# A change to a kernel

A Trainium2 kernel in raw Bass for eight cores. Each change is traced through the code before it is run; then its result is given, and at the end why.

## The inputs

From the reference program:

~~~python
kernel_name = 'mk_sandwich_d1_jaxref_2048_765626'
def setup_inputs(seed: int = 0):
    np.random.seed(seed)
    _w = jnp.asarray
    def _L0_attn_setup():
        import jax, jax.numpy as jnp
        import numpy as np
        D_MODEL = 2048
        N_HEADS = 16
        HEAD_DIM = D_MODEL // N_HEADS
        B, T = (2, 2048)
        key = jax.random.key(seed)
        ks = jax.random.split(key, 9)
        s = 0.02
        x = jax.random.normal(ks[0], (B, T, D_MODEL), dtype=jnp.float32)
        Wq = jax.random.normal(ks[1], (N_HEADS, D_MODEL, HEAD_DIM), dtype=jnp.float32) * s
        bq = jax.random.normal(ks[2], (N_HEADS, HEAD_DIM), dtype=jnp.float32) * s
        Wk = jax.random.normal(ks[3], (N_HEADS, D_MODEL, HEAD_DIM), dtype=jnp.float32) * s
        bk = jax.random.normal(ks[4], (N_HEADS, HEAD_DIM), dtype=jnp.float32) * s
        Wv = jax.random.normal(ks[5], (N_HEADS, D_MODEL, HEAD_DIM), dtype=jnp.float32) * s
        bv = jax.random.normal(ks[6], (N_HEADS, HEAD_DIM), dtype=jnp.float32) * s
        Wo = jax.random.normal(ks[7], (D_MODEL, D_MODEL), dtype=jnp.float32) * s
        bo = jax.random.normal(ks[8], (D_MODEL,), dtype=jnp.float32) * s
        return {'x': x, 'Wq': Wq, 'bq': bq, 'Wk': Wk, 'bk': bk, 'Wv': Wv, 'bv': bv, 'Wo': Wo, 'bo': bo}
    _L0_attn_in = _L0_attn_setup()
    def _L0_ffn_setup():
        import jax, jax.numpy as jnp
        import numpy as np
        EPS = 1e-07
        def per_token_quant_int8(x, eps=EPS):
            absmax = jnp.max(jnp.abs(x), axis=-1, keepdims=True)
            scale = jnp.maximum(absmax, eps) / 127.0
            q = jnp.clip(jnp.round(x / scale), -128, 127).astype(jnp.int8)
            return (q, scale)
        key = jax.random.key(seed)
        k1, k2, k3, k4 = jax.random.split(key, 4)
        B, S, IN, OUT = (4, 4096, 2048, 2048)
        x = jax.random.normal(k1, (B, S, IN), dtype=jnp.float32)
        weight = jax.random.randint(k2, (OUT, IN), -127, 128, dtype=jnp.int32).astype(jnp.int8)
        w_scale = jax.random.uniform(k3, (OUT, 1), dtype=jnp.float32) * 0.01 + 0.0001
        bias = jax.random.normal(k4, (OUT,), dtype=jnp.float32)
        return {'x': x, 'weight': weight, 'w_scale': w_scale, 'bias': bias}
    _L0_ffn_in = _L0_ffn_setup()
    _d = {
        "L0_attn_x": _L0_attn_in["x"],
        "L0_attn_Wq": _L0_attn_in["Wq"],
        "L0_attn_bq": _L0_attn_in["bq"],
        "L0_attn_Wk": _L0_attn_in["Wk"],
        "L0_attn_bk": _L0_attn_in["bk"],
        "L0_attn_Wv": _L0_attn_in["Wv"],
        "L0_attn_bv": _L0_attn_in["bv"],
        "L0_attn_Wo": _L0_attn_in["Wo"],
        "L0_attn_bo": _L0_attn_in["bo"],
        "L0_ffn_weight": _L0_ffn_in["weight"],
        "L0_ffn_w_scale": _L0_ffn_in["w_scale"],
        "L0_ffn_bias": _L0_ffn_in["bias"],
    }
    _x0 = _d["L0_attn_x"]
    _d["L0_attn_x"] = jax.random.normal(jax.random.fold_in(jax.random.key(seed), 1), (4, 4096, 2048), dtype=_x0.dtype)
    del _x0
    return _d
~~~

## The kernel

This version passes the check below. Parts that the changes do not touch are left out, as marked.

~~~python
import contextlib
import numpy as np
import ml_dtypes
import concourse.bass as bass
import concourse.mybir as mybir
from concourse.bass_utils import run_bass_kernel_spmd
F32 = mybir.dt.float32
BF16 = mybir.dt.bfloat16
I8 = mybir.dt.int8
ALU = mybir.AluOpType
AF = mybir.ActivationFunctionType
AX = mybir.AxisListType
LN_EPS = 1e-5
Q_EPS = 1e-7
ROUND = 12582912.0
T, C, H, D = 4096, 2048, 16, 128
NT = T // 128
KC = C // 128
NG = 4
SCALE = float(D) ** -0.5
LAG = 3
END = 10
RP = 16
SB = 10
V2_AT = 10
class Plan:
# ... lines 27 to 31 left out
        self.NQ = sum(n for _, n in queries)
# ... lines 33 to 40 left out
        self.N = len(self.steps)
# ... lines 42 to 55 left out
        self.NB = sum(self.ends)
# ... lines 57 to 80 left out
        last = LAG + 6
# ... lines 82 to 108 left out
        self.kq_end = [1 + self.job_no[("kq", h, self.NJ - 1)] for h in range(H)]
# ... lines 110 to 118 left out
    def bound_due(self, g):
        for h in (g // self.N + 1, g // self.N):
            i = g - (h - 1) * self.N
            if 1 <= h < H and i in self.bound_at:
                return h, self.bound_at[i]
        return None
    def comb_due(self, g):
        for h in (g // self.N, g // self.N - 1):
            i = g - h * self.N
            if 0 <= h < H and i in self.comb_at:
                return h, self.comb_at.index(i)
        return None
    def split_due(self, g):
        for h in (g // self.N, g // self.N - 1):
            i = g - h * self.N
            if 0 <= h < H and i in self.split_at:
                return h, self.split_at.index(i)
        return None
    def copy_due(self, g):
        for h in (g // self.N, g // self.N - 1):
            i = g - h * self.N - LAG
            if self.copies and 0 <= h < H and i in self.first[1:]:
                return h, self.first.index(i) - 1
        return None
    def bounded_before(self, h, j):
        kind = self.jobs[j][0]
        before = [(g, i) for g in (h - 1, h) for i in self.bounds
                  if g >= 0 and self.bounds[i][0] == kind and (g, i) < (h, j)]
        return max(before) if before else None
    def xt(self, t, kc):
        a, n = next((a, n) for a, n in self.chunks if a <= t < a + n)
        return a * 128 * KC + kc * n * 128 + (t - a) * 128
    def frees(self, lo, hi):
        of = [j for j, (kind, c) in enumerate(self.jobs)
              for a, n in [(self.queries if kind == "q" else self.chunks)[c]]
              for x, m in self.chunks if x <= a < x + m
              if x * 128 * KC < hi and (x + m) * 128 * KC > lo]
        return max(of) if of else None
EVEN = [(0, 3), (3, 3), (6, 3), (9, 4), (13, 4), (17, 4)]
PLANS = [
# ... lines 159 to 169 left out
NKM = max(p.NK for p in PLANS)
NQM = max(p.NQ for p in PLANS)
NCM = max(p.NC for p in PLANS)
KQ = max(p.NK + p.NQ for p in PLANS) * 128
SEMS = (["id_in", "const_in", "cst", "wqk0", "wqk1"]
        + ["wv%d%d" % (s, k) for s in range(2) for k in range(4)] + ["bv%d" % g for g in range(NG)]
        + ["x_in%d" % i for i in range(3)]
        + ["bn_a", "ve_a", "sd_a", "rs_a", "nm_a", "ln_a", "tp_mm", "tp_ev"]
        + ["job_mm", "job_ev"] + ["vs%d" % i for i in range(4)] + ["vl0", "vl1"]
        + ["sq_ok", "misc_mm", "misc_rd", "kr_ok", "km_ok", "bt_ok", "pw_ok", "negb_ok"]
        + ["s_mm", "exp_ok", "mask_ok", "pv_mm", "den_mm", "hi_ok", "lo_ok", "rec_ok", "yc_ok", "y_ev"]
        + ["ys%d" % i for i in range(4)]
        + ["wo%d" % i for i in range(4)] + ["w8%d" % i for i in range(4)]
        + ["cw_in", "cf_in", "bo_in", "bo_a", "bo_ok", "yj0", "yj1", "xc0", "xc1", "xc2", "xc3"]
        + ["o_mm", "bn_o", "bn_c", "bn_l", "ag_a", "ag_c", "mv_c", "ve_c", "sd_c", "rs_c", "nm_c",
           "ln2", "x1_ok", "ln3", "am_ok", "sc_ok", "rc_ok", "qt_ok", "qn_ok", "qx0", "qx1",
           "f_mm", "f_ev", "fb_ok", "ln4", "res_ok", "tl_f", "tl_b", "ln5", "tl_ok",
           "out0", "out1", "out2", "out3", "out_l"])
class Seen:
    def __init__(self, eng, sems):
        self.eng, self.sems, self.top = eng, sems, {}
    def wait_ge(self, name, value):
        if value > self.top.get(name, 0):
            self.top[name] = value
            self.eng.wait_ge(self.sems[name], value)
def build_nc():
# ... lines 196 to 198 left out
    def dram(name, shape, dtype, kind=None):
        return (nc.dram_tensor(name, shape, dtype, kind=kind) if kind else
                nc.dram_tensor(name, shape, dtype)).ap()
# ... lines 202 to 210 left out
    wsc_b = dram("wsc_b", [128, C], F32, "ExternalInput")
    fbias_b = dram("fbias_b", [128, C], F32, "ExternalInput")
# ... lines 213 to 217 left out
    with contextlib.ExitStack() as top:
        S = {k: top.enter_context(nc.semaphore(k)) for k in SEMS}
        base = 8448
        area = base + 2 * KC * T
        KB = 1024
        def at(name, shape, dtype, off):
            return nc.alloc_sbuf_tensor_at(name, shape, dtype, offset=off)
        xT = at("xT", [128, KC * T], BF16, base)
        small = area
# ... lines 227 to 229 left out
        ones = at("ones", [128, 128], BF16, small + 768)
        sel2 = at("sel2", [128, 128], BF16, small + 1024)
        sel4 = at("sel4", [128, 128], BF16, small + 1280)
        bqk = at("bqk", [128, 2 * H], F32, small + 1536)
        bn6 = at("bn6", [128, 4, 6], F32, small + 1664)
        mv = at("mv", [128, 2], F32, small + 1760)
        c_ve = at("c_ve", [128, 1], F32, small + 1792)
        c_sd = at("c_sd", [128, 1], F32, small + 1824)
        c_rs = at("c_rs", [128, 4], F32, small + 1856)
        c_nm = at("c_nm", [128, 4], F32, small + 1888)
        kr = at("kr", [128, 2], F32, small + 1920)
        kq4 = at("kq4", [128, 4], F32, small + 1952)
        km1 = at("km1", [128, 1], F32, small + 1984)
# ... lines 243 to 254 left out
        eps = at("eps", [128, 1], F32, small + 2464)
        A = area + 3 * KB
# ... lines 257 to 268 left out
        hi = at("hi", [128, 512], BF16, A + 48 * KB)
        lo = at("lo", [128, 512], BF16, A + 49 * KB)
        P = at("P", [128, RP, 512], BF16, A + 50 * KB)
        rb = at("rb", [128, 512], F32, A + 66 * KB)
        even = PLANS[0].NK * 256
        ysb = [at("ysb%d" % p, [128, 512], F32, A + 8 * KB * p + even) for p in range(2)]
        x1 = [at("x1_0", [128, C], F32, A), at("x1_1", [128, C], F32, A + 8 * KB),
              at("x1_2", [128, C], F32, A + 24 * KB), at("x1_3", [128, C], F32, A + 56 * KB)]
        wrk = at("wrk", [128, C], F32, A + 16 * KB)
        yj = at("yj", [128, 2, H, 128], BF16, A + 32 * KB)
        bohl = at("bohl", [128, C], BF16, A + 40 * KB)
        qn = at("qn", [128, C], BF16, A + 44 * KB)
        fo = at("fo", [128, C], F32, A + 48 * KB)
        qx0 = at("qx0", [128, KC, 128], BF16, A + 64 * KB)
# ... lines 283 to 285 left out
        wsc = at("wsc", [128, C], F32, A + 68 * KB)
        fb = at("fb", [128, C], F32, A + 76 * KB)
        bof = at("bof", [128, C], F32, A + 68 * KB)
        ob = [at("ob0", [128, C], F32, A + 68 * KB), at("ob1", [128, C], F32, A + 76 * KB)]
        bn_o = [at("bno%d" % j, [128, 4, 6], F32, area + 2688 + 96 * j) for j in range(2)]
        bhi = at("bhi", [128, C], BF16, A + 44 * KB)
        with nc.psum_tensor("tp", [128, 4, 1024], BF16) as tp:
            pass
        ps = top.enter_context(nc.psum_tensor("ps", [128, 8, 512], F32))
        S_BANK, Y_BANK, DEN, MISC, JOB = 0, 2, 4, 5, 6
        def xt_cols(pl, t0, n, kc):
            o = pl.xt(t0, kc)
            return xT[:, o:o + n * 128]
        def xt_half(pl, t, u):
            n = (pl.xt(t, 1) - pl.xt(t, 0)) // 128
            o = pl.xt(t, 8 * u)
            first = next(a for a, m in pl.chunks if a <= t < a + m)
            o -= (t - first) * 128
            return xT[:, o:o + 8 * n * 128].rearrange("p (k n) -> p k n", n=n * 128)[
                :, :, (t - first) * 128:(t - first) * 128 + 128]
        def k_cols(pl, h, a, n):
            return kq[h % 2][:, a * 128:(a + n) * 128]
        def q_cols(pl, h, a, n):
            o = (pl.NK + a - pl.q0) * 128
            return kq[h % 2][:, o:o + n * 128]
        def wo_cols(n, kc):
            o = (7 - n) * KC * 512 + kc * 512
            return xT[:, o:o + 512]
        def w8_cols(n, kc):
            o = (3 - n) * KC * 512 + kc * 512
            return xT[:, o:o + 512]
        def qx(pl, j):
            return qx1[j - pl.NQ + 2] if j >= pl.NQ - 2 else qx0
        def ffn(pl, j):
            return fo1 if j == pl.NQ - 2 else fo
        def tile_order(pl):
            order = []
            for j in range(2, pl.NQ):
                order += [("o", j), ("f", j - 2)]
            return order + [("f", pl.NQ - 2), ("f", pl.NQ - 1)]
        def sync_program(sp, pl):
            w = Seen(sp, S)
            NK, NQ, NC, N = pl.NK, pl.NQ, pl.NC, pl.N
            def load_y(j):
                c = next(c for c, (a, m) in enumerate(pl.queries) if j < a - pl.q0 + m)
                if j >= 2:
                    w.wait_ge("o_mm", 4 * (j - 1))
                else:
                    w.wait_ge("s_mm", (H - 1) * N)
                for i in range(4):
                    w.wait_ge("ys%d" % i, 16 * len(range(i, (H - 1) * NC + c + 1, 4)))
                sp.dma_start(out=yj[:, j % 2, :, :], in_=yt_h[j, :, :, :]
                             ).then_inc(S["yj%d" % (j % 2)], 16)
            def load_xc(j):
                if j >= 4:
                    w.wait_ge("out%d" % (j % 4), 16 * (j // 4))
                if j == 0:
                    w.wait_ge("y_ev", H * NC - 1)
                t = pl.q0 + j
                sp.dma_start(out=x1[j % 4][:, :], in_=x_seq[t * 128:(t + 1) * 128, :]
                             ).then_inc(S["xc%d" % (j % 4)], 16)
            def transpose(j):
                w.wait_ge("qn_ok", j + 1)
                if j >= NQ - 2:
                    w.wait_ge("o_mm", 4 * NQ)
                elif j >= 1:
                    w.wait_ge("f_mm", 4 * j)
                else:
                    w.wait_ge("y_ev", H * NC)
                sp.dma_start_transpose(out=qx(pl, j)[:, :, :], in_=qn[:, :]
                                       ).then_inc(S["qx%d" % (j % 2)], 16)
            def load_x(t):
                if t >= 3:
                    w.wait_ge("ln_a", t - 2)
                sp.dma_start(out=xin[:, t % 3, :], in_=x_seq[t * 128:(t + 1) * 128, :]
                             ).then_inc(S["x_in%d" % (t % 3)], 16)
            def store_v(g, t):
                n = pl.v_no[(g, t)]
                w.wait_ge("job_ev", pl.job_no[("v", g, t)] + 1)
                sp.dma_start(out=v_g[g, t * 128:(t + 1) * 128, :], in_=vst[:, n % 4, :]
                             ).then_inc(S["vs%d" % (n % 4)], 16)
            def load_bv(g):
                sp.dma_start(out=bvb[:, g * 512:(g + 1) * 512], in_=bv_b[:, g * 512:(g + 1) * 512]
                             ).then_inc(S["bv%d" % g], 16)
# ... lines 370 to 393 left out
            for h in range(H):
                if h >= 1 and h + 1 < H:
                    load_v(sp, w, pl, h + 1)
                if h == H - 2:
                    w.wait_ge("job_mm", pl.kq_end[H - 2])
                    sp.dma_start(out=bof[0:1, :], in_=bo_row).then_inc(S["bo_in"], 16)
                    sp.dma_start(out=bof[32:33, :], in_=bo_row).then_inc(S["bo_in"], 16)
                for c, (a, m) in enumerate(pl.queries):
                    n = h * pl.NC + c
                    if h == H - 1 and c == NC - 1:
                        load_xc(0)
                        load_y(2)
                    w.wait_ge("y_ev", n + 1)
                    sp.dma_start(
                        out=yt_h[a - pl.q0:a - pl.q0 + m, :, h, :].rearrange("t d q -> d t q"),
                        in_=yT[:, n % 4, 0:m * 128].rearrange("d (t q) -> d t q", q=128)
                        ).then_inc(S["ys%d" % (n % 4)], 16)
                    if h == H - 1 and c == 0:
                        load_y(0)
                        load_y(1)
            w.wait_ge("pv_mm", H * N)
            load_xc(1)
            for i in range(4):
                w.wait_ge("ys%d" % i, 16 * len(range(i, H * NC, 4)))
            load_xc(2)
            w.wait_ge("den_mm", H * pl.NB)
            load_xc(3)
            w.wait_ge("ln2", 1)
            sp.dma_start(out=wsc[:, :], in_=wsc_b).then_inc(S["cw_in"], 16)
            for j in range(1, NQ):
                if j + 2 < NQ:
                    load_y(j + 2)
                transpose(j - 1)
                if j == 1:
                    w.wait_ge("ln2", 2)
                    sp.dma_start(out=fb[:, :], in_=fbias_b).then_inc(S["cf_in"], 16)
                if j == NQ - 1:
                    transpose(j)
                if j >= 2:
                    store_out(sp, w, j - 2)
                if 2 <= j < NQ - 2:
                    load_xc(j + 2)
            store_out(sp, w, NQ - 2)
            for n in range(4):
                w.wait_ge("tl_ok", n + 1)
                sp.dma_start(out=out_t[(NQ - 1) * 128:NQ * 128, n * 512:(n + 1) * 512],
                             in_=x1[(NQ - 1) % 4][:, n * 512:(n + 1) * 512]
# ... lines 441 to 444 left out
        def load_v(sp, w, pl, h):
            g, p = h // 4, h % 2
            last = max(pl.v_no[(g, t)] for t in range(pl.NK))
            for i in range(4):
                w.wait_ge("vs%d" % i, 16 * len(range(i, last + 1, 4)))
            if h < 2:
                w.wait_ge("job_mm", pl.v_end[2])
            else:
                w.wait_ge("pv_mm", (h - 1) * pl.N)
            sp.dma_start(out=v_sb[p][:, 0:pl.NK, :],
                         in_=v_g[g, 0:pl.NK * 128, (h % 4) * 128:(h % 4) * 128 + 128]
                         .rearrange("(t p) d -> p t d", p=128)).then_inc(S["vl%d" % p], 16)
        def store_out(sp, w, j):
            w.wait_ge("res_ok", j + 1)
            sp.dma_start(out=out_t[j * 128:(j + 1) * 128, :], in_=x1[j % 4][:, :]
                         ).then_inc(S["out%d" % (j % 4)], 16)
        def gpsimd_program(g, pl):
            w = Seen(g, S)
            NC, N = pl.NC, pl.N
            def load_wv(grp, k):
                s = grp % 2
                g.dma_start(out=wv[s][:, 4 * k:4 * k + 4, :],
                            in_=wv_p[grp, :, k * 2048:(k + 1) * 2048]
                            ).then_inc(S["wv%d%d" % (s, k)], 16)
            def load_wqk(h):
                p = 0 if h == 0 else (h - 1) % 2
                if h == 1:
                    w.wait_ge("job_mm", pl.kq_end[0])
                if h == 2:
                    w.wait_ge("job_ev", pl.v_end[3])
                    for i in range(4):
                        w.wait_ge("vs%d" % i, 16 * len(range(i, NG * pl.NK, 4)))
                if h >= 3:
                    w.wait_ge("job_mm", pl.kq_end[h - 2])
                g.dma_start(out=wqk[p][:, 0, :, :], in_=wq_p[h, :, :]).then_inc(S["wqk%d" % p], 16)
                g.dma_start(out=wqk[p][:, 1, :, :], in_=wk_p[h, :, :]).then_inc(S["wqk%d" % p], 16)
# ... lines 481 to 557 left out
        def tensor_program(pe, pl):
            w = Seen(pe, S)
            NK, NQ, NJ, NC, N = pl.NK, pl.NQ, pl.NJ, pl.NC, pl.N
            def transposes(t):
                w.wait_ge("ln_a", t + 1)
                for u in (2 * t, 2 * t + 1):
                    if u >= 4:
                        w.wait_ge("tp_ev", u - 3)
                    for k in range(8):
                        kc = (u % 2) * 8 + k
                        mm = pe.transpose(tp[:, u % 4, k * 128:(k + 1) * 128],
                                          xln[:, t % 2, kc * 128:(kc + 1) * 128], ident[:, :])
                    mm.then_inc(S["tp_mm"], 1)
            def open_job(job):
                if job >= 2:
                    w.wait_ge("job_ev", job - 1)
                return JOB + job % 2
            def v_job(grp, t):
                b = open_job(pl.job_no[("v", grp, t)])
                w.wait_ge("tp_ev", 2 * t + 2)
                for kc in range(KC):
                    w.wait_ge("wv%d%d" % (grp % 2, kc // 4), 16 * (grp // 2 + 1))
                    mm = pe.matmul(ps[:, b, :], xt_cols(pl, t, 1, kc), wv[grp % 2][:, kc, :],
                                   start=(kc == 0), stop=(kc == KC - 1))
                mm.then_inc(S["job_mm"], 1)
# ... lines 583 to 596 left out
            def open_misc(*use):
                if pl.misc[use] >= 1:
                    w.wait_ge("misc_rd", pl.misc[use])
# ... lines 600 to 614 left out
            def scores(s):
                h, i = s // N, s % N
                c, v, kt, q0, _ = pl.steps[i]
                a, n = pl.queries[c]
                if v == 0:
                    j = max(pl.job_of[("q", c)], pl.last_k)
                    w.wait_ge("job_ev", pl.job_no[("kq", h, j)] + 1)
                if s >= 2:
                    w.wait_ge("exp_ok", s - 1)
                pe.matmul(ps[:, S_BANK + s % 2, q0 * 128:n * 128], k_cols(pl, h, kt, 1),
                          q_cols(pl, h, a + q0, n - q0), start=True, stop=True
                          ).then_inc(S["s_mm"], 1)
# ... lines 627 to 655 left out
            def combine(h, c):
                sel = sel1 if pl.groups[c] == 1 else sel4
                m = 128 * pl.queries[c][1]
                w.wait_ge("lo_ok", h * NC + c + 1)
                open_misc("comb", h, c)
                pe.matmul(ps[:, MISC, 0:m], sel[:, :], hi[:, 0:m], start=True, stop=False)
                pe.matmul(ps[:, MISC, 0:m], sel[:, :], lo[:, 0:m], start=False, stop=True
                          ).then_inc(S["misc_mm"], 1)
# ... lines 664 to 721 left out
            for kind, j in tile_order(pl):
                if kind == "o":
# ... lines 724 to 726 left out
                    else:
                        w.wait_ge("ln2", j)
                    for n in range(4):
                        if j == 2 and n == 2:
# ... lines 731 to 733 left out
                        for hc in range(H):
                            mm = pe.matmul(ps[:, n, :], yj[:, j % 2, hc, :], wo_cols(n, hc),
                                           start=False, stop=(hc == H - 1))
                        mm.then_inc(S["o_mm"], 1)
                else:
                    w.wait_ge("qx%d" % (j % 2), 16 * (j // 2 + 1))
                    if j == 0:
                        w.wait_ge("lo_ok", H * NC)
                        w.wait_ge("misc_rd", len(pl.misc))
                        w.wait_ge("job_ev", pl.kq_end[H - 1] + 8)
                    if j == NQ - 1:
                        w.wait_ge("ln2", NQ)
                    for n in range(4):
                        w.wait_ge("w8%d" % n, 16)
# ... lines 748 to 752 left out
                                           start=(kc == 0), stop=(kc == KC - 1))
                        mm.then_inc(S["f_mm"], 1)
        def scalar_program(a, pl):
            w = Seen(a, S)
            NK, NQ, NC, N = pl.NK, pl.NQ, pl.NC, pl.N
            for t in range(NK):
                w.wait_ge("ve_a", t + 1)
                if t >= 1:
                    w.wait_ge("rs_a", t)
                a.activation(c_sd[:, :], c_ve[:, :], AF.Sqrt).then_inc(S["sd_a"], 1)
                w.wait_ge("nm_a", t + 1)
                if t >= 2:
                    w.wait_ge("tp_mm", 2 * (t - 1))
                w.wait_ge("x_in%d" % (t % 3), 16 * (t // 3 + 1))
                a.activation(xln[:, t % 2, :], xin[:, t % 3, :], AF.Identity,
                             bias=c_nm[:, t % 4:t % 4 + 1], scale=c_rs[:, t % 4:t % 4 + 1]
                             ).then_inc(S["ln_a"], 1)
                for u in (2 * t, 2 * t + 1):
                    w.wait_ge("tp_mm", u + 1)
                    a.activation(xt_half(pl, t, u % 2),
                                 tp[:, u % 4, :].rearrange("p (k n) -> p k n", n=128), AF.Copy
                                 ).then_inc(S["tp_ev"], 1)
            def copy_values(h, c):
                n, m = h * NC + c, 128 * pl.queries[c][1]
                w.wait_ge("pv_mm", h * N + pl.first[c + 1])
                if n >= 2:
                    w.wait_ge("y_ev", n - 1)
                a.activation(ysb[n % 2][:, 0:m], ps[:, Y_BANK + n % 2, 0:m], AF.Copy
                             ).then_inc(S["yc_ok"], 1)
            for s in range(H * N):
# ... lines 783 to 791 left out
                else:
                    r = s - RP
                    w.wait_ge("pv_mm", r + 1)
                    w.wait_ge("den_mm", (r // N) * pl.NB + pl.batch[r % N] + 1)
                k = (h % 2) * NC + c
                a.activation(P[:, s % RP, q0 * 128:m], ps[:, S_BANK + s % 2, q0 * 128:m],
                             AF.Exp, bias=negb[:, k:k + 1], scale=SCALE).then_inc(S["exp_ok"], 1)
                if pl.copy_due(s):
                    copy_values(*pl.copy_due(s))
            def deviation(i):
                w.wait_ge("ve_c", i + 1)
                if i >= 1:
                    w.wait_ge("rs_c", i)
                a.activation(c_sd[:, :], c_ve[:, :], AF.Sqrt).then_inc(S["sd_c"], 1)
            def quantize(j):
                w.wait_ge("rc_ok", j + 1)
                a.activation(wrk[:, :], wrk[:, :], AF.Identity, bias=rnd[:, :],
                             scale=d_rc[:, j % 2:j % 2 + 1]).then_inc(S["qt_ok"], 1)
            def last_norm(j, i):
                deviation(i)
                w.wait_ge("nm_c", i + 1)
                w.wait_ge("fb_ok", 4 * j + 4)
                a.activation(ffn(pl, j)[:, :], ffn(pl, j)[:, :], AF.Identity,
                             bias=c_nm[:, i % 4:i % 4 + 1],
                             scale=c_rs[:, i % 4:i % 4 + 1]).then_inc(S["ln4"], 1)
            i = 0
            for j in range(NQ + 2):
                if 1 <= j <= NQ:
                    quantize(j - 1)
                if j >= 3:
                    last_norm(j - 3, i)
                    i += 1
                if j < NQ:
                    deviation(i)
                    w.wait_ge("nm_c", i + 1)
                    if j >= 1:
                        w.wait_ge("qn_ok", j)
                    src = ob[j][:, :] if j < 2 else ps[:, 0:4, :].rearrange("p a b -> p (a b)")
                    if j < 2:
                        w.wait_ge("job_ev", pl.kq_end[H - 1] + 4 * j + 4)
                    a.activation(wrk[:, :], src, AF.Identity, bias=c_nm[:, i % 4:i % 4 + 1],
                                 scale=c_rs[:, i % 4:i % 4 + 1]).then_inc(S["ln2"], 1)
                    if j == 0:
                        for s in range(H * N, H * N + LAG + 1):
                            if pl.copy_due(s):
                                copy_values(*pl.copy_due(s))
                    i += 1
                    deviation(i)
                    w.wait_ge("nm_c", i + 1)
                    w.wait_ge("x1_ok", j + 1)
                    a.activation(wrk[:, :], x1[j % 4][:, :], AF.Identity,
                                 bias=c_nm[:, i % 4:i % 4 + 1],
                                 scale=c_rs[:, i % 4:i % 4 + 1]).then_inc(S["ln3"], 1)
                    i += 1
            deviation(i)
            w.wait_ge("nm_c", i + 1)
            for n in range(4):
                w.wait_ge("tl_b", n + 1)
                a.activation(wrk[:, n * 512:(n + 1) * 512], wrk[:, n * 512:(n + 1) * 512],
                             AF.Identity, bias=c_nm[:, i % 4:i % 4 + 1],
                             scale=c_rs[:, i % 4:i % 4 + 1]).then_inc(S["ln5"], 1)
        def vector_program(v, pl):
            w = Seen(v, S)
            NK, NQ, NJ, NC, N = pl.NK, pl.NQ, pl.NJ, pl.NC, pl.N
            v.memset(ones[:, :], 1.0)
            v.memset(sel1[:, :], 0.0)
            v.memset(sel2[:, :], 0.0)
            v.memset(sel4[:, :], 0.0)
            v.memset(half[:, :], 0.5)
            v.memset(rnd[:, :], ROUND)
            v.memset(c127[:, :], 127.0).then_inc(S["bo_a"], 1)
            w.wait_ge("bo_a", 1)
            v.reciprocal(r127[:, :], c127[:, :]).then_inc(S["bo_a"], 1)
            w.wait_ge("bo_a", 2)
            for q in range(4):
                if q < 1:
                    v.memset(sel1[32 * q:32 * q + 1, :], 1.0)
                if q < 2:
                    v.memset(sel2[32 * q:32 * q + 1, :], 1.0)
                last = v.memset(sel4[32 * q:32 * q + 1, :], 1.0)
            last.then_inc(S["cst"], 1)
            stats = {"a": 0, "c": 0}
            def norm_end(parts, i, tag):
                v.bn_aggr(mv[:, :], parts[:, :, :]).then_inc(S["ag_" + tag], 1)
                w.wait_ge("ag_" + tag, i + 1)
                if i >= 1:
                    w.wait_ge("sd_" + tag, i)
                v.tensor_scalar(c_ve[:, :], mv[:, 1:2], LN_EPS, None, ALU.add
                                ).then_inc(S["ve_" + tag], 1)
                w.wait_ge("sd_" + tag, i + 1)
                b = i % 4
                v.reciprocal(c_rs[:, b:b + 1], c_sd[:, :]).then_inc(S["rs_" + tag], 1)
                w.wait_ge("rs_" + tag, i + 1)
                v.tensor_scalar(c_nm[:, b:b + 1], mv[:, 0:1], c_rs[:, b:b + 1], -1.0,
                                ALU.mult, ALU.mult).then_inc(S["nm_" + tag], 1)
            def norm_of(src, i, tag, waits=None):
                for k in range(4):
                    if waits:
                        w.wait_ge(waits[0], waits[1] + k)
                    v.bn_stats(bn6[:, k, :], src[:, k * 512:(k + 1) * 512]
                               ).then_inc(S["bn_" + tag], 1)
                stats[tag] += 4
                w.wait_ge("bn_" + tag, stats[tag])
                norm_end(bn6, i, tag)
            def x_stats(t):
                w.wait_ge("x_in%d" % (t % 3), 16 * (t // 3 + 1))
                if t >= 1:
                    w.wait_ge("nm_a", t)
                if t >= 4:
                    w.wait_ge("ln_a", t - 3)
                norm_of(xin[:, t % 3, :], t, "a")
            def v_out(grp, t):
                n, job = pl.v_no[(grp, t)], pl.job_no[("v", grp, t)]
                w.wait_ge("job_mm", job + 1)
                w.wait_ge("bv%d" % grp, 16)
                if n >= 4:
                    w.wait_ge("vs%d" % (n % 4), 16 * (n // 4))
                v.tensor_tensor(vst[:, n % 4, :], ps[:, JOB + job % 2, :],
                                bvb[:, grp * 512:(grp + 1) * 512], ALU.add
                                ).then_inc(S["job_ev"], 1)
            def kq_out(h, j):
                kind, c = pl.jobs[j]
# ... lines 914 to 922 left out
                v.tensor_scalar(dst, ps[:, JOB + job % 2, 0:n * 128], bqk[:, b:b + 1], None,
                                ALU.add).then_inc(S["job_ev"], 1)
                w.wait_ge("job_ev", job + 1)
                if pl.bounded_before(h, j):
                    w.wait_ge("misc_mm", pl.misc[("bound",) + pl.bounded_before(h, j)] + 1)
                v.tensor_tensor(src, dst, dst, ALU.mult).then_inc(S["sq_ok"], 1)
            def bound_max(h, j):
                kind, i = pl.bounds[j]
# ... lines 931 to 960 left out
            def mask(s):
                h, i = s // N, s % N
                _, _, _, q0, masked = pl.steps[i]
                if not masked:
                    return
                w.wait_ge("exp_ok", s + 1)
                blk = P[:, s % RP, q0 * 128:q0 * 128 + 128]
                v.tensor_tensor(blk, blk, tri[:, :], ALU.mult).then_inc(S["mask_ok"], 1)
            def split_sums(h, c):
                n, r, m = h * NC + c, 32 * pl.groups[c], 128 * pl.queries[c][1]
                w.wait_ge("den_mm", h * pl.NB + pl.batch[pl.first[c + 1] - 1] + 1)
                if n >= 1:
                    w.wait_ge("misc_mm", pl.misc[("comb", (n - 1) // NC, (n - 1) % NC)] + 1)
                v.tensor_copy(hi[0:r, 0:m], ps[0:r, DEN, 0:m]).then_inc(S["hi_ok"], 1)
                w.wait_ge("hi_ok", n + 1)
                v.tensor_tensor(lo[0:r, 0:m], ps[0:r, DEN, 0:m], hi[0:r, 0:m], ALU.subtract
                                ).then_inc(S["lo_ok"], 1)
            def invert(h, c, part):
                n, m = h * NC + c, 128 * pl.queries[c][1]
                use = pl.misc[("comb", h, c)]
                if part == 0:
                    w.wait_ge("misc_mm", use + 1)
                    if n >= 1:
                        w.wait_ge("y_ev", n)
                    v.reciprocal(rb[:, 0:m // 2], ps[:, MISC, 0:m // 2]).then_inc(S["rec_ok"], 1)
                    return
                v.reciprocal(rb[:, m // 2:m], ps[:, MISC, m // 2:m]).then_inc(S["misc_rd"], 1)
                w.wait_ge("rec_ok", n + 1)
                w.wait_ge("misc_rd", use + 1)
                if n >= 4:
                    w.wait_ge("ys%d" % (n % 4), 16 * (n // 4))
                if pl.copies:
                    w.wait_ge("yc_ok", n + 1)
                    v.tensor_tensor(yT[:, n % 4, 0:m], ysb[n % 2][:, 0:m], rb[:, 0:m], ALU.mult
                                    ).then_inc(S["y_ev"], 1)
                    return
                w.wait_ge("pv_mm", h * N + pl.first[c + 1])
                v.tensor_tensor(yT[:, n % 4, 0:m], ps[:, Y_BANK + n % 2, 0:m], rb[:, 0:m], ALU.mult
                                ).then_inc(S["y_ev"], 1)
            def o_out(jj):
                j, n = jj // 4, jj % 4
                job = pl.kq_end[H - 1] + jj
                src = ps[:, JOB + job % 2, :]
                w.wait_ge("o_mm", jj + 1)
                w.wait_ge("bo_ok", 1)
                v.bn_stats(bn_o[j][:, n, :], src).then_inc(S["bn_o"], 1)
                v.tensor_copy(ob[j][:, n * 512:(n + 1) * 512], src).then_inc(S["job_ev"], 1)
# ... lines 1008 to 1052 left out
            def quant_scale(j):
                w.wait_ge("ln3", j + 1)
                v.tensor_reduce(d_am[:, :], wrk[:, :], AX.X, ALU.max, apply_absolute_value=True
                                ).then_inc(S["am_ok"], 1)
                w.wait_ge("am_ok", j + 1)
                v.tensor_scalar(insc[:, j:j + 1], d_am[:, :], Q_EPS, r127[:, :], ALU.max,
                                ALU.mult).then_inc(S["sc_ok"], 1)
                w.wait_ge("sc_ok", j + 1)
                v.reciprocal(d_rc[:, j % 2:j % 2 + 1], insc[:, j:j + 1]).then_inc(S["rc_ok"], 1)
            def quant_out(j):
                w.wait_ge("qt_ok", j + 1)
                if j >= 1:
                    w.wait_ge("qx%d" % ((j - 1) % 2), 16 * ((j - 1) // 2 + 1))
                else:
                    w.wait_ge("bo_ok", 1)
                v.tensor_scalar(qn[:, :], wrk[:, :], ROUND, None, ALU.subtract
                                ).then_inc(S["qn_ok"], 1)
            def f_out(j, n):
                w.wait_ge("f_mm", 4 * j + n + 1)
                if n == 0:
                    w.wait_ge("cw_in", 16)
                    if 1 <= j < NQ - 2:
                        w.wait_ge("res_ok", j)
                v.scalar_tensor_tensor(ffn(pl, j)[:, n * 512:(n + 1) * 512], ps[:, 4 + n, :],
                                       insc[:, j:j + 1], wsc[:, n * 512:(n + 1) * 512],
                                       ALU.mult, ALU.mult).then_inc(S["f_ev"], 1)
            def first_residual(j):
                w.wait_ge("ln2", j + 1)
                w.wait_ge("xc%d" % (j % 4), 16 * (j // 4 + 1))
                v.tensor_tensor(x1[j % 4][:, :], wrk[:, :], x1[j % 4][:, :], ALU.add
                                ).then_inc(S["x1_ok"], 1)
            def second_norm(j, i):
                w.wait_ge("x1_ok", j + 1)
                w.wait_ge("nm_c", i)
                norm_of(x1[j % 4][:, :], i, "c")
            def last_norm(j, i):
                w.wait_ge("nm_c", i)
                norm_of(ffn(pl, j)[:, :], i, "c", ("fb_ok", 4 * j + 1))
            def last_residual(j):
                w.wait_ge("ln4", j + 1)
                v.tensor_tensor(x1[j % 4][:, :], ffn(pl, j)[:, :], x1[j % 4][:, :], ALU.add
                                ).then_inc(S["res_ok"], 1)
            def tail_part(n):
                part = wrk[:, n * 512:(n + 1) * 512]
                w.wait_ge("f_mm", 4 * NQ - 3 + n)
                v.scalar_tensor_tensor(part, ps[:, n, :], insc[:, NQ - 1:NQ],
                                       wsc[:, n * 512:(n + 1) * 512], ALU.mult, ALU.mult
                                       ).then_inc(S["tl_f"], 1)
                w.wait_ge("cf_in", 16)
                w.wait_ge("tl_f", n + 1)
                v.tensor_tensor(part, part, fb[:, n * 512:(n + 1) * 512], ALU.add
                                ).then_inc(S["tl_b"], 1)
                w.wait_ge("tl_b", n + 1)
                v.bn_stats(bn_o[0][:, n, :], part).then_inc(S["bn_l"], 1)
            last = (H - 1, NC - 1)
            w.wait_ge("bn_o", 4)
            norm_end(bn_o[0], 0, "c")
            o_out(4)
            split_sums(*last)
            o_out(5)
            first_residual(0)
            o_out(6)
            second_norm(0, 1)
            o_out(7)
            quant_scale(0)
            invert(*last, 0)
            quant_out(0)
            invert(*last, 1)
            w.wait_ge("y_ev", H * NC)
            w.wait_ge("exp_ok", H * N)
            w.wait_ge("pv_mm", H * N)
            w.wait_ge("den_mm", H * pl.NB)
            w.wait_ge("misc_mm", len(pl.misc))
            w.wait_ge("bn_o", 8)
            norm_end(bn_o[1], 2, "c")
            first_residual(1)
            second_norm(1, 3)
            quant_scale(1)
            i = 4
            for j in range(2, NQ):
                quant_out(j - 1)
                if j >= 3:
                    last_norm(j - 3, i)
                    last_residual(j - 3)
                    i += 1
                w.wait_ge("nm_c", i)
                norm_of(ps[:, 0:4, :].rearrange("p a b -> p (a b)"), i, "c", ("o_mm", 4 * j + 1))
                f_out(j - 2, 0)
                first_residual(j)
                f_out(j - 2, 1)
                second_norm(j, i + 1)
                f_out(j - 2, 2)
                f_out(j - 2, 3)
                quant_scale(j)
                i += 2
            quant_out(NQ - 1)
            last_norm(NQ - 3, i)
            f_out(NQ - 2, 0)
            f_out(NQ - 2, 1)
            last_residual(NQ - 3)
            f_out(NQ - 2, 2)
            f_out(NQ - 2, 3)
            last_norm(NQ - 2, i + 1)
            tail_part(0)
            last_residual(NQ - 2)
            for n in range(1, 4):
                tail_part(n)
            i += 2
            w.wait_ge("bn_l", 4)
            w.wait_ge("nm_c", i)
            norm_end(bn_o[0], i, "c")
            for n in range(4):
                x = x1[(NQ - 1) % 4][:, n * 512:(n + 1) * 512]
                w.wait_ge("ln5", n + 1)
                v.tensor_tensor(x, wrk[:, n * 512:(n + 1) * 512], x, ALU.add
                                ).then_inc(S["tl_ok"], 1)
        def sync(sp):
            even = sp.value_load(place) == 0
            with sp.If(even):
                sync_program(sp, PLANS[0])
            with sp.Else():
                sync_program(sp, PLANS[1])
        def gpsimd(g):
            even = g.value_load(place) == 0
            with g.If(even):
                gpsimd_program(g, PLANS[0])
            with g.Else():
                gpsimd_program(g, PLANS[1])
        def tensor(pe):
            even = pe.value_load(place) == 0
            with pe.If(even):
                tensor_program(pe, PLANS[0])
            with pe.Else():
                tensor_program(pe, PLANS[1])
        def scalar(a):
            even = a.value_load(place) == 0
            with a.If(even):
                scalar_program(a, PLANS[0])
            with a.Else():
                scalar_program(a, PLANS[1])
        def vector(v):
            even = v.value_load(place) == 0
            with v.If(even):
                vector_program(v, PLANS[0])
            with v.Else():
                vector_program(v, PLANS[1])
# ... lines 1199 to 1205 left out
def make_in_maps(x, Wq, bq, Wk, bk, Wv, bv, Wo, bo, w8, w_scale, fbias):
    bf = ml_dtypes.bfloat16
    B = x.shape[0]
    def per_head(w):
        return np.ascontiguousarray(
            w.reshape(H, KC, 128, D).transpose(0, 2, 1, 3).reshape(H, 128, C))
    def per_group(w):
        return np.ascontiguousarray(
            w.reshape(KC, 128, 4, 512).transpose(2, 1, 0, 3).reshape(4, 128, KC * 512))
# ... lines 1215 to 1221 left out
    wsc_b = np.ascontiguousarray(np.broadcast_to(w_scale.reshape(1, C), (128, C)))
# ... lines 1223 to 1226 left out
    for core in range(2 * B):
# ... lines 1228 to 1238 left out
def assemble_out(results, B):
    out = np.empty((B, T, C), np.float32)
    for core in range(2 * B):
        b, h = divmod(core, 2)
        pl = PLANS[h]
        o = np.asarray(results[core]["out"])
        for j in range(pl.NQ):
            t = pl.tiles[pl.q0 + j]
            out[b, t * 128:(t + 1) * 128, :] = o[j * 128:(j + 1) * 128, :]
    return out
_NC_CACHE = {}
def kernel(L0_attn_x, L0_attn_Wq, L0_attn_bq, L0_attn_Wk, L0_attn_bk,
# ... lines 1251 to 1253 left out
    B = x.shape[0]
# ... lines 1255 to 1267 left out
~~~

## The check

Each version is built for the chip and then run in the instruction-level simulator with its race detector on. The run must end, and the outputs must be finite and agree with the reference within bounds. A version can fail by a data race, a semaphore race, a deadlock, NaN or inf, wrong values, a read of memory that it has not written, or a refusal by the build. The simulator fills memory that was never written with NaN and refuses most reads of bytes that still belong to an earlier tile. The race detector takes semaphore waits and drains, with what follows from them, as order. Queue order serves between TensorE's matmuls and transposes, except in the row-tile case below; on another engine it does not order a compute instruction's write after an earlier compute instruction's read, whatever the distance. It also counts as data races, when nothing orders them, two engines on one PSUM bank and 32-partition quadrant, reads included; two matmuls from different row tiles of one tiling mode into one bank and quadrant; and two Pool instructions in which different Q7 cores both read or both write the same 16 partitions, the cores being counted from each operand's start partition. A wait on an engine's compute instruction covers its earlier compute instructions. Most reads of SBUF or PSUM bytes last written under another tensor's name are refused, padding included.

## Change 1, to the kernel above

~~~diff
--- before.py
+++ after.py
@@ -174,14 +174,14 @@
 SEMS = (["id_in", "const_in", "cst", "wqk0", "wqk1"]
         + ["wv%d%d" % (s, k) for s in range(2) for k in range(4)] + ["bv%d" % g for g in range(NG)]
         + ["x_in%d" % i for i in range(3)]
-        + ["bn_a", "ve_a", "sd_a", "rs_a", "nm_a", "ln_a", "tp_mm", "tp_ev"]
+        + ["bn_a", "sd_a", "rs_a", "nm_a", "ln_a", "tp_mm", "tp_ev"]
         + ["job_mm", "job_ev"] + ["vs%d" % i for i in range(4)] + ["vl0", "vl1"]
         + ["sq_ok", "misc_mm", "misc_rd", "kr_ok", "km_ok", "bt_ok", "pw_ok", "negb_ok"]
         + ["s_mm", "exp_ok", "mask_ok", "pv_mm", "den_mm", "hi_ok", "lo_ok", "rec_ok", "yc_ok", "y_ev"]
         + ["ys%d" % i for i in range(4)]
         + ["wo%d" % i for i in range(4)] + ["w8%d" % i for i in range(4)]
         + ["cw_in", "cf_in", "bo_in", "bo_a", "bo_ok", "yj0", "yj1", "xc0", "xc1", "xc2", "xc3"]
-        + ["o_mm", "bn_o", "bn_c", "bn_l", "ag_a", "ag_c", "mv_c", "ve_c", "sd_c", "rs_c", "nm_c",
+        + ["o_mm", "bn_o", "bn_c", "bn_l", "ag_a", "ag_c", "sd_c", "rs_c", "nm_c",
            "ln2", "x1_ok", "ln3", "am_ok", "sc_ok", "rc_ok", "qt_ok", "qn_ok", "qx0", "qx1",
            "f_mm", "f_ev", "fb_ok", "ln4", "res_ok", "tl_f", "tl_b", "ln5", "tl_ok",
            "out0", "out1", "out2", "out3", "out_l"])
@@ -233,7 +233,6 @@
         bqk = at("bqk", [128, 2 * H], F32, small + 1536)
         bn6 = at("bn6", [128, 4, 6], F32, small + 1664)
         mv = at("mv", [128, 2], F32, small + 1760)
-        c_ve = at("c_ve", [128, 1], F32, small + 1792)
         c_sd = at("c_sd", [128, 1], F32, small + 1824)
         c_rs = at("c_rs", [128, 4], F32, small + 1856)
         c_nm = at("c_nm", [128, 4], F32, small + 1888)
@@ -403,6 +402,10 @@
                     if h == H - 1 and c == NC - 1:
                         load_xc(0)
                         load_y(2)
+                        w.wait_ge("pv_mm", H * N)
+                        load_xc(1)
+                        w.wait_ge("ln2", 1)
+                        sp.dma_start(out=wsc[:, :], in_=wsc_b).then_inc(S["cw_in"], 16)
                     w.wait_ge("y_ev", n + 1)
                     sp.dma_start(
                         out=yt_h[a - pl.q0:a - pl.q0 + m, :, h, :].rearrange("t d q -> d t q"),
@@ -411,27 +414,23 @@
                     if h == H - 1 and c == 0:
                         load_y(0)
                         load_y(1)
-            w.wait_ge("pv_mm", H * N)
-            load_xc(1)
+            transpose(0)
             for i in range(4):
                 w.wait_ge("ys%d" % i, 16 * len(range(i, H * NC, 4)))
             load_xc(2)
+            load_y(3)
+            w.wait_ge("ln2", 2)
+            sp.dma_start(out=fb[:, :], in_=fbias_b).then_inc(S["cf_in"], 16)
             w.wait_ge("den_mm", H * pl.NB)
             load_xc(3)
-            w.wait_ge("ln2", 1)
-            sp.dma_start(out=wsc[:, :], in_=wsc_b).then_inc(S["cw_in"], 16)
-            for j in range(1, NQ):
+            for j in range(2, NQ):
                 if j + 2 < NQ:
                     load_y(j + 2)
                 transpose(j - 1)
-                if j == 1:
-                    w.wait_ge("ln2", 2)
-                    sp.dma_start(out=fb[:, :], in_=fbias_b).then_inc(S["cf_in"], 16)
                 if j == NQ - 1:
                     transpose(j)
-                if j >= 2:
-                    store_out(sp, w, j - 2)
-                if 2 <= j < NQ - 2:
+                store_out(sp, w, j - 2)
+                if j + 2 < NQ:
                     load_xc(j + 2)
             store_out(sp, w, NQ - 2)
             for n in range(4):
@@ -756,10 +755,10 @@
             w = Seen(a, S)
             NK, NQ, NC, N = pl.NK, pl.NQ, pl.NC, pl.N
             for t in range(NK):
-                w.wait_ge("ve_a", t + 1)
+                w.wait_ge("ag_a", t + 1)
                 if t >= 1:
                     w.wait_ge("rs_a", t)
-                a.activation(c_sd[:, :], c_ve[:, :], AF.Sqrt).then_inc(S["sd_a"], 1)
+                a.activation(c_sd[:, :], mv[:, 1:2], AF.Sqrt, bias=eps[:, :]).then_inc(S["sd_a"], 1)
                 w.wait_ge("nm_a", t + 1)
                 if t >= 2:
                     w.wait_ge("tp_mm", 2 * (t - 1))
@@ -799,10 +798,10 @@
                 if pl.copy_due(s):
                     copy_values(*pl.copy_due(s))
             def deviation(i):
-                w.wait_ge("ve_c", i + 1)
+                w.wait_ge("ag_c", i + 1)
                 if i >= 1:
                     w.wait_ge("rs_c", i)
-                a.activation(c_sd[:, :], c_ve[:, :], AF.Sqrt).then_inc(S["sd_c"], 1)
+                a.activation(c_sd[:, :], mv[:, 1:2], AF.Sqrt, bias=eps[:, :]).then_inc(S["sd_c"], 1)
             def quantize(j):
                 w.wait_ge("rc_ok", j + 1)
                 a.activation(wrk[:, :], wrk[:, :], AF.Identity, bias=rnd[:, :],
@@ -815,34 +814,33 @@
                              bias=c_nm[:, i % 4:i % 4 + 1],
                              scale=c_rs[:, i % 4:i % 4 + 1]).then_inc(S["ln4"], 1)
             i = 0
-            for j in range(NQ + 2):
-                if 1 <= j <= NQ:
-                    quantize(j - 1)
-                if j >= 3:
-                    last_norm(j - 3, i)
+            for j in range(NQ):
+                deviation(i)
+                w.wait_ge("nm_c", i + 1)
+                if j >= 1:
+                    w.wait_ge("qn_ok", j)
+                src = ob[j][:, :] if j < 2 else ps[:, 0:4, :].rearrange("p a b -> p (a b)")
+                if j < 2:
+                    w.wait_ge("job_ev", pl.kq_end[H - 1] + 4 * j + 4)
+                a.activation(wrk[:, :], src, AF.Identity, bias=c_nm[:, i % 4:i % 4 + 1],
+                             scale=c_rs[:, i % 4:i % 4 + 1]).then_inc(S["ln2"], 1)
+                if j == 0:
+                    for s in range(H * N, H * N + LAG + 1):
+                        if pl.copy_due(s):
+                            copy_values(*pl.copy_due(s))
+                deviation(i + 1)
+                w.wait_ge("nm_c", i + 2)
+                w.wait_ge("x1_ok", j + 1)
+                a.activation(wrk[:, :], x1[j % 4][:, :], AF.Identity,
+                             bias=c_nm[:, (i + 1) % 4:(i + 1) % 4 + 1],
+                             scale=c_rs[:, (i + 1) % 4:(i + 1) % 4 + 1]).then_inc(S["ln3"], 1)
+                quantize(j)
+                i += 2
+                if j >= 2:
+                    last_norm(j - 2, i)
                     i += 1
-                if j < NQ:
-                    deviation(i)
-                    w.wait_ge("nm_c", i + 1)
-                    if j >= 1:
-                        w.wait_ge("qn_ok", j)
-                    src = ob[j][:, :] if j < 2 else ps[:, 0:4, :].rearrange("p a b -> p (a b)")
-                    if j < 2:
-                        w.wait_ge("job_ev", pl.kq_end[H - 1] + 4 * j + 4)
-                    a.activation(wrk[:, :], src, AF.Identity, bias=c_nm[:, i % 4:i % 4 + 1],
-                                 scale=c_rs[:, i % 4:i % 4 + 1]).then_inc(S["ln2"], 1)
-                    if j == 0:
-                        for s in range(H * N, H * N + LAG + 1):
-                            if pl.copy_due(s):
-                                copy_values(*pl.copy_due(s))
-                    i += 1
-                    deviation(i)
-                    w.wait_ge("nm_c", i + 1)
-                    w.wait_ge("x1_ok", j + 1)
-                    a.activation(wrk[:, :], x1[j % 4][:, :], AF.Identity,
-                                 bias=c_nm[:, i % 4:i % 4 + 1],
-                                 scale=c_rs[:, i % 4:i % 4 + 1]).then_inc(S["ln3"], 1)
-                    i += 1
+            last_norm(NQ - 2, i)
+            i += 1
             deviation(i)
             w.wait_ge("nm_c", i + 1)
             for n in range(4):
@@ -859,6 +857,7 @@
             v.memset(sel4[:, :], 0.0)
             v.memset(half[:, :], 0.5)
             v.memset(rnd[:, :], ROUND)
+            v.memset(eps[:, :], LN_EPS)
             v.memset(c127[:, :], 127.0).then_inc(S["bo_a"], 1)
             w.wait_ge("bo_a", 1)
             v.reciprocal(r127[:, :], c127[:, :]).then_inc(S["bo_a"], 1)
@@ -872,12 +871,9 @@
             last.then_inc(S["cst"], 1)
             stats = {"a": 0, "c": 0}
             def norm_end(parts, i, tag):
-                v.bn_aggr(mv[:, :], parts[:, :, :]).then_inc(S["ag_" + tag], 1)
-                w.wait_ge("ag_" + tag, i + 1)
                 if i >= 1:
                     w.wait_ge("sd_" + tag, i)
-                v.tensor_scalar(c_ve[:, :], mv[:, 1:2], LN_EPS, None, ALU.add
-                                ).then_inc(S["ve_" + tag], 1)
+                v.bn_aggr(mv[:, :], parts[:, :, :]).then_inc(S["ag_" + tag], 1)
                 w.wait_ge("sd_" + tag, i + 1)
                 b = i % 4
                 v.reciprocal(c_rs[:, b:b + 1], c_sd[:, :]).then_inc(S["rs_" + tag], 1)
@@ -1114,10 +1110,10 @@
             o_out(6)
             second_norm(0, 1)
             o_out(7)
+            invert(*last, 0)
             quant_scale(0)
-            invert(*last, 0)
+            invert(*last, 1)
             quant_out(0)
-            invert(*last, 1)
             w.wait_ge("y_ev", H * NC)
             w.wait_ge("exp_ok", H * N)
             w.wait_ge("pv_mm", H * N)
@@ -1130,34 +1126,29 @@
             quant_scale(1)
             i = 4
             for j in range(2, NQ):
-                quant_out(j - 1)
-                if j >= 3:
-                    last_norm(j - 3, i)
-                    last_residual(j - 3)
-                    i += 1
                 w.wait_ge("nm_c", i)
                 norm_of(ps[:, 0:4, :].rearrange("p a b -> p (a b)"), i, "c", ("o_mm", 4 * j + 1))
+                if j == 2:
+                    quant_out(1)
+                first_residual(j)
                 f_out(j - 2, 0)
-                first_residual(j)
+                second_norm(j, i + 1)
                 f_out(j - 2, 1)
-                second_norm(j, i + 1)
                 f_out(j - 2, 2)
+                quant_scale(j)
                 f_out(j - 2, 3)
-                quant_scale(j)
-                i += 2
-            quant_out(NQ - 1)
-            last_norm(NQ - 3, i)
-            f_out(NQ - 2, 0)
-            f_out(NQ - 2, 1)
-            last_residual(NQ - 3)
-            f_out(NQ - 2, 2)
-            f_out(NQ - 2, 3)
-            last_norm(NQ - 2, i + 1)
+                last_norm(j - 2, i + 2)
+                quant_out(j)
+                last_residual(j - 2)
+                i += 3
+            for n in range(4):
+                f_out(NQ - 2, n)
+            last_norm(NQ - 2, i)
             tail_part(0)
             last_residual(NQ - 2)
             for n in range(1, 4):
                 tail_part(n)
-            i += 2
+            i += 1
             w.wait_ge("bn_l", 4)
             w.wait_ge("nm_c", i)
             norm_end(bn_o[0], i, "c")
~~~

### Trace

1. The diff in order.
- SEMS: `ve_a`, `ve_c` and `mv_c` go; buffer `c_ve` goes.
- Sync, last head, `c == NC - 1`: `load_xc(1)` and the `wsc` load now come before `w.wait_ge("y_ev", n + 1)`.
- Sync tail: `transpose(0)`, the `ys` waits, `load_xc(2)`, `load_y(3)`, `fb`, `load_xc(3)`; the loop starts at 2.
- Scalar: Sqrt reads `mv[:, 1:2]` with `bias=eps`, waiting on `ag_*`. `quantize(j)` follows `ln3`, and `last_norm(j - 2, i)` follows that.
- Vector: `memset(eps)`; `norm_end` without the add; both `invert` parts before `quant_out(0)`; main loop reordered, with `last_norm(j - 2, i + 2)`.

2. `eps` and `mv`. `eps` is a [128,1] fp32 at small+2464, still allocated. Its memset precedes every `bn_aggr`, and Scalar's wait on `ag_a` covers earlier Vector instructions. A pointer bias is legal for an ACTIVATE. Can `bn_aggr` overwrite `mv` while Sqrt i-1 reads it? `w.wait_ge("sd_" + tag, i)` now stands before `bn_aggr`. Can it overwrite `mv` while the `c_nm` op reads it? `x_stats` waits `nm_a` t, and `second_norm` and `last_norm` wait `nm_c` i. For `norm_end(bn_o[1], 2, "c")`, `quant_scale(0)` waited `ln3` 1, which Scalar issues after `nm_c` 2. No gap there. `c_ve`, `ve_*` and `mv_c` have no user left in the printed lines.

3. `c_sd` and the ring of four. `deviation(i)` keeps `w.wait_ge("rs_c", i)`. Slot i % 4 of `c_rs` is written after `sd_c` i+1. Scalar raises that after its activation for i-1, so the use for i-4 has finished.

4. Norm numbering. Vector: o0 is 0, x1_0 is 1, o1 is 2, x1_1 is 3. For j=2: 4, 5, then the FFN norm of tile 0 at 6. For j=3: 7, 8, 9. Scalar at j=2 starts with i=4, uses 4 and 5, then `last_norm(0, 6)`, i=7. After the loop both take tile NQ-2 at i, then the tail at i+1. Vector's `i += 1` before the tail agrees with Scalar's.

5. Can the new order cross-wait? For j=2:
- Vector aggregates norm 4 and issues `quant_out(1)`; Scalar's `quantize(1)` needed `rc_ok` 2, given before the loop.
- Scalar's `ln2` 3 waits `qn_ok` 2, which then arrives. `first_residual(2)` waits `ln2` 3 and `xc2`.
- `f_out(0, n)` needs `f_mm` 1 to 4; PE's `("o", 2), ("f", 0)` needs `qx0`, from `transpose(0)`.
- Scalar does `quantize(2)` before `last_norm(0, 6)`; Vector gives `rc_ok` 3 before norm 6. Then `quant_out(2)` waits `qt_ok` 3, and `last_residual(0)` waits `ln4` 1. This closes.

A middle trip, j=3: `f_out(1, 0)` waits `res_ok` 1, already given by `last_residual(0)`. At the last trip j=NQ-1, `quant_out(NQ - 1)` lets both final transposes go, and `f_out(NQ - 2, n)` follows. The FFN bias adds behind `fb_ok` are among the left-out Pool lines and are not judged.

6. Sync order. `load_y(2)` waits `o_mm` 4, and `load_y(3)` waits 8; both belong to o tiles before the printed tail loop. `load_y(4)` at j=2 waits 12. O tile 2 has its `yj` load already. `ln2` 1 does not need the last `y_ev`: its Scalar activation wants `nm_c` 1 and `job_ev` `kq_end + 4`, all given before `invert(*last, 1)`. So the new early wait on `ln2` 1 does not block that store for ever.

7. `wsc` at A+68K to A+76K lies over `ob0` and `bof`. `ob0` is read by the first `ln2` activation, and the DMA waits `ln2` 1. `fb` over `ob1` waits `ln2` 2. `bof`'s consumer is in left-out lines; Vector's `bo_ok` wait comes before `ob0` is written, which suggests the `bof` use ended. `transpose(0)` comes after `y_ev` H*NC, which guards the `qx0`/`rb` overlap at A+66K.

8. `load_xc(1)` writes `x1_1`, A+8192 to A+16384. What else lives there? `ysb[p]` is at `A + 8 * KB * p + even`, with `even = PLANS[0].NK * 256`. `EVEN` covers tiles 0 to 20, so if it is plan 0's chunk list (the PLANS lines are left out), NK is 21 and `even` is 5376. Then `ysb[1]` is A+13568 to A+15616, wholly inside `x1_1`. For any NK from 1 to 24 it lies inside, and still partly up to 31.

9. Who uses `ysb[1]` last? H is 16, so n = H*NC-1 is odd and n % 2 = 1. The last `copy_values` runs on Scalar in the `j == 0` block: s = H*N+LAG gives i = N, the end of the last group as `first[c + 1]` is used. It comes after the `ln2` activation, and writes `ysb[1]`. `invert(*last, 1)` then reads `ysb[1][:, 0:m]` on Vector and raises `y_ev` to H*NC.

10. What now orders `load_xc(1)` with these two? Before the change, it came after the loop, whose last wait was `w.wait_ge("y_ev", n + 1)` = H*NC, so copy and read were both finished. Now its waits are `y_ev` H*NC-1 (from `load_xc(0)`), `o_mm` 4 and the `ys` waits (from `load_y(2)`), and `pv_mm` H*N. None follows the last copy: `copy_values` itself waits only for `pv_mm`, `y_ev` n-1 and earlier Scalar work. Is there an order the other way? Neither the copy nor `invert` waits `xc1`; its first waiter is `first_residual(1)`, after both. `y_ev` H*NC-1 protects only `ysb[0]`, read for n = H*NC-2, which serves `x1_0`. So the DMA into `x1_1` is unordered with Scalar's write and Vector's read of the same bytes.

11. Does this path run? It needs `pl.copies` true on a plan. The flag's assignment is left out, but the offset of `ysb` is built from `PLANS[0].NK`, just behind that plan's values, so plan 0 is the copying plan by its layout. On a plan without copies the collision is absent, but each pair of cores runs both plans.

12. `load_xc(2)` (A+24K) still follows `y_ev` H*NC and the `ys` waits; `load_xc(3)` (A+56K, over P) still waits `den_mm`. `x1[j % 4]` reuse waits `out`. These hold.

13. Weighing: no wait cycle and no unwritten operand shows up. The missing `y_ev` H*NC before `load_xc(1)` leaves a DMA write over `ysb[1]` against the last copy and its read. The detector should report that before any wrong output is compared. The forecast is a data race; the remaining doubt is the left-out `copies` flag and plan list.

Verdict before the run: it fails with a data race (chance of passing: 6 in 100).

### Result

The version failed with a data race.

~~~text
RaceCondition: Single-core race (core 0)
WRITE(ysb1_92) without proper synchronization with prior op WRITE(x1_1_94) that updates xc1 to 16, but this WRITE only waited on xc1 >= 0. The prior op is SDMA packets on HWDGE queue of SP (qSPDynamicHW) engines 0,1,2,3,4,5,6,7,8,9,10,11,12,13,14,15 (#229 on engine 0).
Prior Instruction I-588 :  SP DMACopy out=[dt.float32@x1_1_94_set:[[2048, 128], [1, 2048]]] in=[dt.float32@x_seq_set+262144:[[2048, 128], [1, 2048]]] queue=qSPDynamicHW mode=Copy oob_is_err=True cce_op=AluOpType.bypass single_packet=False ant_dge_precooked=True  update:S[xc1]+=16
Current Instruction I-33294 : ACT Activation out=[dt.float32@ysb1_92_set:[[512, 128], [1, 512]]] in=[dt.float32@ps_set+1536:[[4096, 128], [1, 512]], 0, 1, 0] func=ActivationFunctionType.Copy  update:S[yc_ok]++1
~~~

## Trying a fix

Steps 8 to 10 found this: the message's prior op is the `xc1` DMA I-588 into `x1_1`, its current one the last `ysb[1]` copy I-33294. A repair must put `load_xc(1)` behind `y_ev` H*NC; `wsc`, over `ob0`, may stay early.

~~~diff
--- before.py
+++ after.py
@@ -404,5 +404,4 @@
                         load_y(2)
                         w.wait_ge("pv_mm", H * N)
-                        load_xc(1)
                         w.wait_ge("ln2", 1)
                         sp.dma_start(out=wsc[:, :], in_=wsc_b).then_inc(S["cw_in"], 16)
@@ -415,4 +414,5 @@
                         load_y(0)
                         load_y(1)
+            load_xc(1)
             transpose(0)
             for i in range(4):
~~~

The loop's last wait, `y_ev` H*NC, follows both the copy and `invert(*last, 1)`, and the earlier `pv_mm` wait still precedes the load. No cycle appears: `xc1` is first awaited by `first_residual(1)`, after that `y_ev`. `transpose(0)` needs no new `den_mm` wait, since `split_sums` waits for it before the last `y_ev`. A later fault in the reordered tail, especially against the left-out Pool and PE lines, remains the risk; passing is likely. Chance of passing: 86 in 100.

The patched version passed the check.

The run confirms the forecast: the fault is gone and no second one showed; the patched version was not run on a chip. The patch cures, giving up only the early `x1_1` load; `wsc` stays early. "must put `load_xc(1)` behind `y_ev` H*NC" is too strong: an address for `x1_1` already free then would serve too. That `split_sums` covers the final `den_mm` is likely, resting on the left-out `batch`.

## Why change 1 failed

Bytes shared by two buffers need an order between the last use under one name and the first write under the other. Here a DMA queue and two other engines use them, and the check takes semaphore waits and drains, with what follows from them, as that order. In the unchanged kernel `load_xc(1)` stood after the head loop, whose closing `y_ev` wait gave that order. The Trainium skill's DMA page makes the full completion count the signal that data has landed. A chip could overwrite residual input with attention values, or the reverse (not run).

The trace in hindsight. The forecast was right. Step 10 decided it, with the addresses of step 8.

Step 5, "`quant_out(NQ - 1)` lets both final transposes go": `transpose(NQ - 2)` waits `qn_ok` NQ-1, met already by `quant_out(NQ - 2)`; only `transpose(NQ - 1)` needs NQ. Step 10, "protects only `ysb[0]`": `y_ev` H*NC-1 also covers `ysb[1]` up to n = H*NC-3; only its last use stays open.

The message settles the doubt of step 11: core 0 runs the copies. Its source offset 262144 = 128 * 2048 is tile 1, so q0 is 0 there. NK = 21 in step 8 rested on the left-out plan list, as it says; steps 6 and 7 leaned partly on left-out matmul and `bof` lines. The patched version keeps the early `wsc` load and passed.

To carry over. When a DMA load is moved ahead of a wait, compute the byte range of its destination and of every buffer aliased with it, and check that the order that remains puts every use of those bytes that must precede the load before it, including copies issued late on another engine.
